# A change to a kernel

A Trainium2 kernel in raw Bass. Each change is traced through the code before it is run; then its result is given, and at the end why.

## The inputs

From the reference program:

~~~python
kernel_name = 'mk_gnn_resnorm_d1_gnn_r8_608c05'
~~~

The reference program's inputs, by name, type and shape:

~~~text
x: float32 [6250, 256]
src: int32 [200000]
dst: int32 [200000]
L0_gnn_W_gc: float32 [256, 256]
L0_gnn_b_gc: float32 [256]
L0_gnn_W_res: float32 [256, 256]
L0_gnn_b_res: float32 [256]
L0_gnn_Wg: float32 [256, 64]
L0_gnn_bg: float32 [64]
L0_gnn_w1: float32 [64, 256, 512]
L0_gnn_b1: float32 [64, 512]
L0_gnn_w2: float32 [64, 512, 256]
L0_gnn_b2: float32 [64, 256]
L0_gnn_gamma: float32 [256]
L0_gnn_beta: float32 [256]
~~~

## The kernel

This version passes the check below. Parts that the changes do not touch are left out, as marked.

~~~python
import concourse.bass as bass
from concourse import mybir
from contextlib import ExitStack
F32 = mybir.dt.float32
BF16 = mybir.dt.bfloat16
I32 = mybir.dt.int32
U32 = mybir.dt.uint32
I16 = mybir.dt.int16
ALU = mybir.AluOpType
ACT = mybir.ActivationFunctionType
AX = mybir.AxisListType
P = 128
N, D, EDGES = 6250, 256, 200000
H, EX, TOPK, CAP = 512, 64, 2, 1024
BN_EPS = LN_EPS = 1e-5
NT = -(-N // P)
LAST = N - (NT - 1) * P
NPAD = NT * P
EB = -(-EDGES // (P * P))
EFULL = EDGES // P
ETAIL = EDGES - EFULL * P
CPG = 8
COLS = EB * P
GCOLS = COLS // CPG
RING = 6
HOTS = 2
GROUPS = -(-EDGES // (P * CPG))
STEPS = -(-GROUPS // RING)
LASTQ = GROUPS - (STEPS - 1) * RING
LASTJ = -(-EDGES // P) - (GROUPS - 1) * CPG
HB = 32
HQ = 2
SLOTCH = CAP // P
SC = EX * SLOTCH
MAIN = 3
TG = 7
NB = NT // TG
PAD_SRC = NPAD - 1
PAD_DST = 50 * P
UNUSED = 1.0e6
DVE_NORMS = 4
DK, HK = D // P, H // P
LO = P
HI = NPAD // LO
HBATCH = -(-(-(-EDGES // P)) // HB)
def graph_moe_kernel(nc, x, src, dst, W_gc, b_gc, W_res, b_res, Wg, bg, w1, b1, w2, b2, gamma, beta, out):
    ctx = ExitStack()
    with ctx:
        def sb(name, shape, dt=F32):
            return ctx.enter_context(nc.sbuf_tensor(name, shape, dt))
        def sem(name):
            return ctx.enter_context(nc.semaphore(name))
        table = nc.dram_tensor("table", (NPAD, D), F32, kind="Internal").ap()
        nodes = nc.dram_tensor("nodes", (NPAD, D), F32, kind="Internal").ap()
        y2 = nc.dram_tensor("y2", (TOPK * NPAD, D), F32, kind="Internal").ap()
# ... lines 56 to 71 left out
        acc_flat = acc[:, :, :].rearrange("p t d -> p (t d)")
        raw_src = acc_flat[:, 0:COLS].bitcast(I32).rearrange("p (b e) -> p b e", e=P)
        raw_dst = acc_flat[:, COLS:2 * COLS].bitcast(I32).rearrange("p (b e) -> p b e", e=P)
        srcT = sb("srcT", [P, COLS])
        dstT = sb("dstT", [P, COLS])
        high0 = RING // 2 * CPG * (D + 1)
        stage = sb("stage", [P, high0 + CPG * P])
        ring_low = sb("ring", [P, RING // 2, CPG, D + 1])
        ring_high = stage[:, 0:high0].rearrange("p (q j r) -> p q j r", q=RING // 2, j=CPG)
        ring_idx = sb("ring_idx", [P, RING, CPG], I32)
        hot_low = sb("hot", [P, CPG, P])
        hot = (hot_low[:, :, :], stage[:, high0:high0 + CPG * P].rearrange("p (j d) -> p j d", j=CPG))
        slots = sb("slots", [P, 2, SC], I32)
        hotx = slots[:, :, :].rearrange("p a s -> p (a s)").bitcast(F32).rearrange("p (j d) -> p j d", j=CPG)
        loT = hot_low[:, :, :].rearrange("p j d -> p (j d)")[:, 0:COLS // 2].bitcast(BF16)
        hiT = slots[:, 0:2, :].rearrange("p a s -> p (a s)").bitcast(F32)[:, 0:COLS // 2].bitcast(BF16)
        dstx = sb("dstx", [P, CPG])
        dstq = sb("dstq", [P, HOTS, CPG])
        neg_tile = sb("neg_tile", [P, NT])
        neg_base = sb("neg_base", [P, GCOLS])
        mnmx = sb("mnmx", [P, 2, EB])
        rng_f = sb("rng_f", [EB, 2, P // CPG])
        rng_i = sb("rng_i", [EB, 2, P // CPG], I32)
        rng = sb("rng", [1, 2, GCOLS])
        code = sb("code", [1, GCOLS], I32)
        deg = sb("deg", [P, NT])
        rs = sb("rs", [P, NT])
        tmp = sb("tmp", [P, NT])
        mS = sb("mS", [P, D])
        xS = sb("xS", [P, D])
        tS = sb("tS", [P, 4, P])
        yS = sb("yS", [P, D])
        ytS = sb("ytS", [P, DK, P])
        lg = sb("lg", [P, EX])
        v8 = sb("v8", [P, 8])
        i8 = sb("i8", [P, 8], U32)
        i8f = sb("i8f", [P, TOPK])
        pick = sb("pick", [P, TOPK, EX], BF16)
        picked = sb("picked", [P, EX], BF16)
        taken = sb("taken", [P, EX], BF16)
        tri = sb("tri", [P, P], BF16)
        ones_b = sb("ones_b", [P, P], BF16)
        junk = sb("junk", [P, TOPK, EX], BF16)
        rk = sb("rk", [P, TOPK])
        rki = sb("rki", [P, 3, TOPK], I32)
        rkf = sb("rkf", [P, 2, TOPK])
        qs = sb("qs", [P, TOPK])
# ... lines 119 to 128 left out
        nch_f = sb("nch_f", [1, EX])
        nch_i = sb("nch_i", [1, EX], I32)
        b1r = sel[0:EX, :, :].rearrange("p k s -> p (k s)").bitcast(F32)
        b1T = sb("b1T", [P, HK, EX])
# ... lines 133 to 140 left out
        def piece(n):
            taken_to[0] += n
            return arena[:, taken_to[0] - n:taken_to[0]]
        xg = piece(2 * MAIN * D).rearrange("p (b k d) -> p b k d", b=2, k=MAIN)
        xgT = piece(MAIN * D).rearrange("p (k c r) -> p k c r", k=MAIN, c=DK)
# ... lines 146 to 153 left out
        mean, var, vroot, scale = xS, yS, tS[:, 0:DK, :].rearrange("p c r -> p (c r)"), tS[:, DK:2 * DK, :].rearrange("p c r -> p (c r)")
        xtra_idx = sb("xtra_idx", [P, 2], I32)
        stats = srcT[:, 0:TG * 6].rearrange("p (t s) -> p t s", s=6)
        mv = srcT[:, TG * 6:TG * 6 + 2 * NT].rearrange("p (t s) -> p t s", s=2)
        banks = [ctx.enter_context(nc.psum_tensor(f"bank{i}", [P, 512], F32)) for i in range(8)]
# ... lines 159 to 163 left out
        GB = TG * D
        s0 = 3 * GB
        SFX = 656
        sfx = stage[0:1, s0:s0 + 2 * SFX].rearrange("o (a g) -> o a g", a=2)
        code_f = stage[0:1, s0 + 2 * SFX:s0 + 2 * SFX + GCOLS]
        sfx_one = code[:, :].bitcast(F32)
        scaled = [home[:, b * GB:(b + 1) * GB].rearrange("p (t d) -> p t d", t=TG)
                  for home in (stage, ring_flat) for b in range(3)]
        SCALED = len(scaled)
        ini = sem("ini")
        const_p = sem("const_p")
        const_d = sem("const_d")
        src_loaded, dst_loaded, x_loaded, w_loaded = sem("src_loaded"), sem("dst_loaded"), sem("x_loaded"), sem("w_loaded")
        srch_f, dst_f = sem("srch_f"), sem("dst_f")
        tr_done, tr_copied = sem("tr_done"), sem("tr_copied")
        hots_ready, hist_mm = sem("hots_ready"), sem("hist_mm")
        mm_tr, mm_red, mm_row, nb_done = sem("mm_tr"), sem("mm_red"), sem("mm_row"), sem("nb_done")
        deg_ready, deg_sqrt, rs_ready = sem("deg_ready"), sem("deg_sqrt"), sem("rs_ready")
        h_ready = sem("h_ready")
        ha_ready, table_first, table_rest = sem("ha_ready"), sem("table_first"), sem("table_rest")
        acc_zero, numbers_ready = sem("acc_zero"), sem("numbers_ready")
        code_ready = sem("code_ready")
        idx_ready = sem("idx_ready")
        gath = [sem(f"gath{q}") for q in range(RING)]
        hot_ready, group_mm, acc_added = sem("hot_ready"), sem("group_mm"), sem("acc_added")
        high_ones = sem("high_ones")
        hotx_ready, groupx_mm = sem("hotx_ready"), sem("groupx_mm")
        nd_recip, nd_root = sem("nd_recip"), sem("nd_root")
        nd_deg, nd_sqrt, nd_in, nd_tr, nd_t = sem("nd_deg"), sem("nd_sqrt"), sem("nd_in"), sem("nd_tr"), sem("nd_t")
        nd_proj, nd_y, nd_yst, nd_ytr, nd_yt, nd_logit = (sem("nd_proj"), sem("nd_y"), sem("nd_yst"), sem("nd_ytr"),
                                                          sem("nd_yt"), sem("nd_logit"))
        nd_pick, nd_rank, nd_sel, nd_slot = sem("nd_pick"), sem("nd_rank"), sem("nd_sel"), sem("nd_slot")
        y2_zeroed = sem("y2_zeroed")
        nd_stored = sem("nd_stored")
        slots_mm, tokens_clear, slots_ready = sem("slots_mm"), sem("tokens_clear"), sem("slots_ready")
        tables_done, gb_in, gap_ready, exp_ready = sem("tables_done"), sem("gb_in"), sem("gap_ready"), sem("exp_ready")
        b1_t = sem("b1_t")
        w1_in, w2_in, b2_in = ([sem(f"{w}_in{par}") for par in range(2)] for w in ("w1", "w2", "b2"))
        gathered = [[sem(f"gathered{par}{k}") for k in range(MAIN)] for par in range(2)]
        scattered = [[sem(f"scattered{par}{k}") for k in range(MAIN)] for par in range(2)]
        tokens_t, tokens_s, w1_free = sem("tokens_t"), sem("tokens_s"), sem("w1_free")
# ... lines 205 to 209 left out
        xtra_l1, xtra_h, xtra_l2, xtra_out, xtra_scattered = (sem("xtra_l1"), sem("xtra_h"), sem("xtra_l2"), sem("xtra_out"),
                                                              sem("xtra_scattered"))
        xtra_all, pool_starts, act_starts = sem("xtra_all"), sem("pool_starts"), sem("act_starts")
        y2_in = [sem("y2_in0"), sem("y2_in1")]
        combined, mean_mm, centered, squared, sq_used, var_mm = (sem("combined"), sem("mean_mm"), sem("centered"),
                                                                 sem("squared"), sem("sq_used"), sem("var_mm"))
        var_ready, var_sqrt, lnvar_ready, lnvar_sqrt = sem("var_ready"), sem("var_sqrt"), sem("lnvar_ready"), sem("lnvar_sqrt")
        roots_ready, normed_d = sem("roots_ready"), sem("normed_d")
        normed, stored = sem("normed"), sem("stored")
        def nth(e, par):
            return e // 2 if isinstance(e, int) else (e - par) // 2
        def landed(e, par):
            return nth(e, par) * 16 + 16
        def prior_scatter(e, par):
            return nth(e, par) * 16
        def out_bank(k):
            return banks[6 + k % 2][:, 0:D]
        def ring(q):
            return ring_low[:, q, :, :] if q < RING // 2 else ring_high[:, q - RING // 2, :, :]
        iota_ps = banks[5][:, 3 * P:4 * P]
        block = ctx.enter_context(nc.Block())
        T_BANKS = (4, 5, 6, 7)
        NTR = -(-EB // 4)
        LISTS = 3
        def group_code(eng, g):
            return eng.value_load(code[0:1, bass.ds(g, 1)], min_val=0, max_val=(1 << 24) - 1)
        def field(eng, c, k):
            return nc.s_assert_within(eng.snap((c >> (6 * k)) & 63), 0, NT if k > 1 else NT - 1,
                                      skip_runtime_bounds_check_because="the tables hold tiles below NT")
        def a_tile(t):
            return nc.s_assert_within(t, 0, NT - 1, skip_runtime_bounds_check_because="the codes hold tiles below NT")
        DEPTH = 3
        def ticks_of_group(eng, c, tick):
            before = field(eng, c, 2)
            now = field(eng, c, 3)
            with eng.If(now > before):
                i = a_tile(before)
                def behind(k, stage):
                    with eng.If(i > k - 1):
                        stage(nc.s_assert_within(i - k, 0, NT - 1 - k,
                                                 skip_runtime_bounds_check_because="the branch holds it above zero"))
                tick(i, behind)
        def last_ticks(eng, tick):
            i = field(eng, group_code(eng, GROUPS - 1), 3)
            with eng.If(i < NT):
                with eng.Fori(i, NT) as t:
                    t = a_tile(t)
                    def behind(k, stage):
                        with eng.If(t > k - 1):
                            stage(nc.s_assert_within(t - k, 0, NT - 1 - k,
                                                     skip_runtime_bounds_check_because="the branch holds it above zero"))
                    tick(t, behind)
            for t in range(NT, NT + DEPTH):
                def behind(k, stage):
                    if t - k < NT:
                        stage(t - k)
                tick(None, behind)
        def inv_sqrt(dve, r, s, d):
            dve.reciprocal(r, s)
            dve.drain()
            dve.tensor_tensor(s, r, r, ALU.mult)
            dve.drain()
            dve.tensor_tensor(s, s, d, ALU.mult)
            dve.drain()
            dve.tensor_scalar(s, s, -0.5, 1.5, ALU.mult, ALU.add)
            dve.drain()
            dve.tensor_tensor(r, r, s, ALU.mult)
        @block.sync
        def _(sp):
            sp.wait_ge(ini, 1)
            for raw, edges, loaded in ((raw_src, src, src_loaded), (raw_dst, dst, dst_loaded)):
                nb = EB - 1
                sp.dma_start(raw[:, 0:nb, :], edges[0:nb * P * P].rearrange("(b r e) -> r b e", r=P, e=P)).then_inc(loaded, 16)
# ... lines 283 to 293 left out
            sp.dma_start(b1r[:, :], b1).then_inc(w_loaded, 16)
            y2v = y2.rearrange("(p r) d -> p (r d)", p=P)
            with sp.Fori(0, TOPK * NPAD // P // 2) as i:
                sp.dma_start(y2v[:, bass.ds(i * (2 * D), 2 * D)], zeros[:, :]).then_inc(y2_zeroed, 16)
            for g in range(NB):
                sp.wait_ge((h_ready, ha_ready)[g % 2], g // 2 + 1)
                tv = table[g * TG * P:(g + 1) * TG * P, :].rearrange("(t p) r -> p t r", p=P)
                sp.dma_start(tv, scaled[g % SCALED]).then_inc(table_rest if g else table_first, 16)
            def weights(e, par, first):
                if not first:
                    sp.wait_ge(w1_free, e - 1)
                sp.dma_start(w1s[:, par, :, :], w1[bass.ds(e, 1), :, :].rearrange("o (k p) h -> p (o k) h", p=P)).then_inc(w1_in[par], 16)
                if not first:
                    for k in range(MAIN):
                        sp.wait_ge(l2_done[k], e - 1)
                    sp.wait_ge(out_ready, MAIN * e - MAIN)
                sp.dma_start(w2s[:, par, :, :], w2[bass.ds(e, 1), :, :].rearrange("o (j p) d -> p (o j) d", p=P)).then_inc(w2_in[par], 16)
                sp.dma_start(b2s[:, par, :], b2[bass.ds(e, 1), :].rearrange("o d -> (o d)").partition_broadcast(P)).then_inc(b2_in[par], 16)
            sp.wait_ge(slots_mm, 1)
            weights(0, 0, True)
            weights(1, 1, True)
            sp.wait_ge(tables_done, 1)
            sp.dma_start(gb[:, 0, :], gamma.partition_broadcast(P)).then_inc(gb_in, 16)
            sp.dma_start(gb[:, 1, :], beta.partition_broadcast(P)).then_inc(gb_in, 16)
            with sp.Fori(1, EX // 2) as i:
                weights(i * 2, 0, False)
                weights(i * 2 + 1, 1, False)
            for par in range(2):
                for k in range(MAIN):
                    sp.wait_ge(scattered[par][k], 16 * EX // 2)
            sp.wait_ge(xtra_all, 1)
            for k in range(MAIN):
                sp.wait_ge(l2_done[k], EX)
            sp.wait_ge(out_ready, MAIN * EX)
            y2t = y2.rearrange("(k t p) d -> p k t d", k=TOPK, p=P)
            for g in range(NB):
                if g >= 2:
                    sp.wait_ge(combined, g - 1)
                for k in range(TOPK):
                    sp.dma_start(ybuf[:, g % 2, k, :, :], y2t[:, k, g * TG:(g + 1) * TG, :]).then_inc(y2_in[g % 2], 16)
            for g in range(NB):
                sp.wait_ge(normed, g + 1)
                if g == NB - 1:
                    sp.wait_ge(normed_d, 1)
                full = TG if g < NB - 1 else TG - 1
                r = g * TG * P
                sp.dma_start(out[r:r + full * P, :].rearrange("(t p) d -> p t d", p=P), acc[:, g * TG:g * TG + full, 0:D]).then_inc(stored, 16)
            sp.dma_start(out[(NT - 1) * P:N, :], acc[0:LAST, NT - 1, 0:D]).then_inc(stored, 16)
            sp.wait_ge(stored, 16 * (NB + 1))
        @block.gpsimd
        def _(pool):
# ... lines 345 to 354 left out
            pool.iota(hnum[:, :, :], pattern=[[NT, TOPK], [1, NT]], base=1, channel_multiplier=0,
                      allow_small_or_imprecise_dtypes=True).then_inc(const_p, 1)
            node_reg, row_reg = pool.alloc_register("last_node"), pool.alloc_register("last_row")
            pool.reg_mov(node_reg, N - 1)
            pool.reg_mov(row_reg, TOPK * NPAD - 1)
            last_node, last_row = node_reg, row_reg
            def start():
                pool.sem_inc(pool_starts, 1)
            pool.wait_ge(table_first, 16)
            pool.wait_ge(table_rest, 16 * (NB - 1))
            pool.memset(ring_low[:, :, :, D:D + 1], 1.0).then_inc(const_p, 1)
            pool.wait_ge(const_p, 7)
            def gather(it, first, final=False):
                for q in range(LASTQ if final else RING):
                    if first and q == RING // 2:
                        pool.wait_ge(code_ready, 1)
                        pool.memset(ring_high[:, :, :, D:D + 1], 1.0).then_inc(high_ones, 1)
                    pool.wait_ge(idx_ready, it * RING + (q + 1))
                    if not first:
                        pool.wait_ge(acc_added, it * RING + (q - RING + 1))
                    start()
                    for j in range(LASTJ if final and q == LASTQ - 1 else CPG):
                        pool.indirect_dma_start(
                            out=ring(q)[:, j, 0:D], out_offset=None, in_=table[:, :],
                            in_offset=bass.IndirectOffsetOnAxis(ap=ring_idx[:, q, j:j + 1], axis=0)).then_inc(gath[q], 16)
            gather(0, True)
            with pool.Fori(1, STEPS - 1) as it:
                gather(it, False)
            gather(STEPS - 1, False, True)
            pool.wait_ge(y2_zeroed, 16 * (TOPK * NPAD // P // 2))
            pool.wait_ge(acc_added, GROUPS)
            pool.memset(xg[:, :, :, :], 0.0).then_inc(tokens_clear, 1)
            pool.memset(xgx[:, :], 0.0).then_inc(tokens_clear, 1)
            pool.wait_ge(tokens_clear, 2)
            pool.wait_ge(nd_stored, 16 * NT + 16)
            pool.wait_ge(slots_ready, 1)
            def load_slots(e, par, first):
                if not first:
                    pool.wait_ge(tokens_t, e - 1)
                    start()
                for k in range(MAIN):
                    col = e * SLOTCH + k
                    pool.indirect_dma_start(
                        out=xg[:, par, k, :], out_offset=None, in_=nodes[:, :],
                        in_offset=bass.IndirectOffsetOnAxis(ap=gidx[:, col:col + 1], axis=0),
                        bounds_check=last_node, oob_is_err=False).then_inc(gathered[par][k], 16)
            def store_slots(e, par):
                for k in range(MAIN):
                    col = e * SLOTCH + k
                    pool.wait_ge(out_ready, e * MAIN + (k + 1))
                    start()
                    pool.indirect_dma_start(
                        out=y2[:, :], out_offset=bass.IndirectOffsetOnAxis(ap=sidx[:, col:col + 1], axis=0),
                        in_=outs[:, par, k, :], in_offset=None,
                        bounds_check=last_row, oob_is_err=False).then_inc(scattered[par][k], 16)
            nextra = pool.alloc_register("pool_nextra")
            pool.reg_mov(nextra, 0)
            def extra_chunks(e, nch):
                with pool.If(nch > MAIN):
                    with pool.Fori(MAIN, nch) as k:
                        col = nc.s_assert_within(k + e * SLOTCH, 0, SC - 1,
                                                 skip_runtime_bounds_check_because="no expert has more than SLOTCH chunks")
                        pool.reg_add(nextra, nextra, 1)
                        n = pool.snap(nextra, min_val=1, max_val=EX * SLOTCH)
                        pool.tensor_copy(xtra_idx[:, 0:1], gidx[:, bass.ds(col, 1)])
                        pool.tensor_copy(xtra_idx[:, 1:2], sidx[:, bass.ds(col, 1)]).then_inc(xtra_copied, 1)
                        pool.wait_ge(xtra_copied, n)
                        start()
                        pool.indirect_dma_start(
                            out=xgx[:, :], out_offset=None, in_=nodes[:, :],
                            in_offset=bass.IndirectOffsetOnAxis(ap=xtra_idx[:, 0:1], axis=0),
                            bounds_check=last_node, oob_is_err=False).then_inc(xtra_gathered, 16)
# ... lines 427 to 434 left out
            def chunks_of(e):
                return pool.value_load(nch_i[0:1, e:e + 1], min_val=1, max_val=SLOTCH)
            load_slots(0, 0, True)
            load_slots(1, 1, True)
            pool.wait_ge(tables_done, 1)
            for e in range(EX):
# ... lines 441 to 443 left out
                store_slots(e, e % 2)
            pool.sem_inc(xtra_all, 1)
        @block.scalar
        def _(act):
            act.wait_ge(const_p, 2)
            act.activation(iota_n, iota_b[:, :].unsqueeze(2).to_broadcast([P, LO, HB]), ACT.Copy).then_inc(numbers_ready, 1)
            n = 0
            for which in range(LISTS):
                target = (loT, hiT, dstT)[which]
                for c in range(NTR):
                    w = min(4, EB - 4 * c) * P
                    act.wait_ge(tr_done, n + 1)
                    act.activation(target[:, c * 512:c * 512 + w], banks[T_BANKS[n % 4]][:, 0:w], ACT.Copy).then_inc(tr_copied, 1)
                    n += 1
            act.wait_ge(srch_f, 2)
            act.wait_ge(dst_f, 1)
            for t in range(0, NT, TG):
                act.activation(acc[:, t:t + TG, :], zeros[:, 0:D + 1].unsqueeze(1).to_broadcast([P, TG, D + 1]),
                               ACT.Copy).then_inc(acc_zero, 1)
            act.wait_ge(deg_ready, 1)
            act.activation(tmp[:, :], deg[:, :], ACT.Sqrt).then_inc(deg_sqrt, 1)
            act.sem_inc(nd_stored, 16)
            act.sem_inc(nd_yst, 1)
            act.wait_ge(x_loaded, 32)
            act.wait_ge(rs_ready, 1)
            for g in range(1, NB, 2):
                for t in range(TG):
                    tile = g * TG + t
                    last = act.activation(scaled[g][:, t, :], xs[:, tile, :], ACT.Identity, scale=rs[:, tile:tile + 1])
                last.then_inc(ha_ready, 1)
            act.wait_ge(mm_red, 1)
            act.dma_start(rng[0:1, 0, :], rng_f[:, 0, :]).then_inc(mm_row, 16)
            act.dma_start(rng[0:1, 1, :], rng_f[:, 1, :]).then_inc(mm_row, 16)
            act.wait_ge(b1_t, 1)
            act.activation(b1T[:, :, :], banks[3][:, 0:HK * EX], ACT.Copy)
            act.drain()
            def indices(it, q, first):
                if not first:
                    act.wait_ge(gath[q], it * (16 * CPG))
                act.activation(ring_idx[:, q, :], srcT[:, bass.ds((it * RING + q) * CPG, CPG)], ACT.Copy).then_inc(idx_ready, 1)
            def tick(i, behind):
                if i is not None:
                    act.wait_ge(nd_deg, i + 1)
                    act.activation(mS[:, :], acc[:, bass.ds(i, 1), 0:D], ACT.Copy)
                    act.activation(xS[:, :], xs[:, bass.ds(i, 1), :], ACT.Copy).then_inc(nd_in, 1)
                    act.activation(tmp[:, bass.ds(i, 1)], deg[:, bass.ds(i, 1)], ACT.Sqrt).then_inc(nd_sqrt, 1)
                def transposed_y(t):
                    act.wait_ge(nd_ytr, t + 1)
                    act.activation(ytS[:, :, :], banks[5][:, 0:D], ACT.Copy).then_inc(nd_yt, 1)
                behind(1, transposed_y)
                if i is not None:
                    act.wait_ge(nd_tr, i + 1)
                    act.activation(tS[:, :, :], banks[3][:, :], ACT.Copy).then_inc(nd_t, 1)
                def keep_y(t):
                    act.wait_ge(nd_y, t + 1)
                    act.dma_start(nodes[bass.ds(t * P, P), :], yS[:, :]).then_inc(nd_stored, 16)
                    act.activation(acc[:, bass.ds(t, 1), 0:D], yS[:, :], ACT.Copy).then_inc(nd_yst, 1)
                behind(1, keep_y)
                if i is not None:
                    r, d, s = rs[:, bass.ds(i, 1)], deg[:, bass.ds(i, 1)], tmp[:, bass.ds(i, 1)]
                    act.wait_ge(nd_recip, i + 1)
                    act.activation(s, r, ACT.Square)
                    act.drain()
                    act.activation(s, s, ACT.Identity, scale=d)
                    act.drain()
                    act.activation(s, s, ACT.Copy, scale=-0.5, bias=1.5)
                    act.drain()
                    act.activation(r, s, ACT.Identity, scale=r).then_inc(nd_root, 1)
            LEAD = RING
            for q in range(LEAD):
                indices(0, q, True)
            act.wait_ge(code_ready, 1)
            def step(it, first):
                for q in range(RING):
                    ahead = q + LEAD
                    indices(it + ahead // RING, ahead % RING, first and ahead < RING)
                    ticks_of_group(act, group_code(act, it * RING + q), tick)
            step(0, True)
            with act.Fori(1, STEPS - 1) as it:
                step(it, False)
            it = STEPS - 1
            for q in range(LASTQ):
                ticks_of_group(act, group_code(act, it * RING + q), tick)
            last_ticks(act, tick)
            act.wait_ge(gap_ready, 1)
            act.activation(gate[:, :, 1], gate[:, :, 1], ACT.Exp).then_inc(exp_ready, 1)
            nextra = act.alloc_register("act_nextra")
            act.reg_mov(nextra, 0)
            def expert(e, first):
                act.drain()
                act.activation(b1e[:, :], b1T[:, :, bass.ds(e, 1)], ACT.Copy)
                act.drain()
                nch = act.value_load(nch_i[0:1, bass.ds(e, 1)], min_val=1, max_val=SLOTCH)
                def hidden(k):
                    for j in range(HK):
                        last = act.activation(h1[:, k, j, :], banks[2 + k][:, j * P:(j + 1) * P], ACT.Gelu,
                                              bias=b1e[:, j:j + 1])
                    last.then_inc(h1_ready[k], 1)
                for k in range(MAIN):
                    act.wait_ge(l1_done[k], e + 1)
                    if not first:
                        act.wait_ge(l2_done[k], e)
                    if k == 0:
                        hidden(k)
                    else:
                        act.sem_inc(act_starts, 1)
                        with act.If(nch > k):
                            hidden(k)
                        with act.Else():
                            act.sem_inc(h1_ready[k], 1)
                with act.If(nch > MAIN):
                    with act.Fori(MAIN, nch) as k:
                        act.reg_add(nextra, nextra, 1)
                        n = act.snap(nextra, min_val=1, max_val=EX * SLOTCH)
                        act.wait_ge(xtra_l1, n)
                        for j in range(HK):
# ... lines 560 to 562 left out
            expert(0, True)
            with act.Fori(1, EX) as e:
                expert(e, False)
            for g in range(NB):
                act.wait_ge(centered, g + 1)
                if g >= 2:
# ... lines 569 to 572 left out
            def normalise(g):
                act.wait_ge(roots_ready, g + 1)
                for t in range(TG if g < NB - 1 else TG - DVE_NORMS):
                    tile = g * TG + t
                    last = act.activation(acc[:, tile, 0:D], acc[:, tile, 0:D], ACT.Identity, bias=deg[:, tile:tile + 1],
                                          scale=rs[:, tile:tile + 1])
                last.then_inc(normed, 1)
# ... lines 580 to 586 left out
        def _(dve):
# ... lines 588 to 622 left out
            dve.wait_ge(numbers_ready, 1)
            def hist(i, first, n=HQ):
                for q in range(n):
                    if not first:
                        dve.wait_ge(hist_mm, i * HQ + (q - HQ + 1))
                    cols = bass.ds((i * HQ + q) * HB, HB)
                    dve.tensor_tensor(lo_hot[:, q, :, :], iota_n[:, 0:LO, :],
                                      loT[:, cols].unsqueeze(1).to_broadcast([P, LO, HB]), ALU.is_equal)
                    dve.tensor_tensor(hi_hot[:, q, :, :], iota_n[:, 0:HI, :],
                                      hiT[:, cols].unsqueeze(1).to_broadcast([P, HI, HB]),
                                      ALU.is_equal).then_inc(hots_ready, 1)
# ... lines 634 to 644 left out
            def scale_nodes(g):
                if g >= SCALED:
                    dve.wait_ge(table_first, 16)
                for t in range(TG):
                    tile = g * TG + t
                    last = dve.tensor_scalar(scaled[g % SCALED][:, t, :], xs[:, tile, :], rs[:, tile:tile + 1], None, ALU.mult)
                last.then_inc(h_ready, 1)
# ... lines 652 to 686 left out
            dve.drain()
            dve.tensor_copy(code[:, :], code_f[:, :]).then_inc(code_ready, 1)
            dve.wait_ge(nb_done, 1)
            dve.tensor_scalar(neg_base[:, :], banks[1][:, 0:GCOLS], -float(P), None, ALU.mult)
            dve.wait_ge(acc_zero, NB)
            dve.wait_ge(w_loaded, 16 * 7)
            dve.tensor_tensor(bias[:, :], bias[:, :], yS[:, :], ALU.add)
# ... lines 694 to 697 left out
            dve.reg_mov(extra, 0)
            def one_hots(it, q, first=False):
                g = it * RING + q
                if not (first and q < HOTS):
                    dve.wait_ge(group_mm, it * RING + (q - HOTS + 1))
                dve.tensor_scalar(dstq[:, q % HOTS, :], dstT[:, bass.ds(g * CPG, CPG)], neg_base[:, bass.ds(g, 1)], None, ALU.add)
                dve.drain()
                dve.tensor_tensor(hot[q % HOTS], iota_ps.unsqueeze(1).to_broadcast([P, CPG, P]),
                                  dstq[:, q % HOTS, :].unsqueeze(2).to_broadcast([P, CPG, P]), ALU.is_equal).then_inc(hot_ready, 1)
            def extras(g, c):
                first_tile, last_tile = field(dve, c, 0), field(dve, c, 1)
                with dve.If(last_tile > first_tile):
                    with dve.Fori(first_tile + 1, last_tile + 1) as tile:
# ... lines 711 to 716 left out
                        dve.tensor_tensor(hotx[:, :, :], iota_ps.unsqueeze(1).to_broadcast([P, CPG, P]),
                                          dstx[:, :].unsqueeze(2).to_broadcast([P, CPG, P]), ALU.is_equal).then_inc(hotx_ready, 1)
                        dve.drain()
                        dve.wait_ge(groupx_mm, n)
# ... lines 721 to 727 left out
                def project(t):
                    r = rs[:, bass.ds(t, 1)]
                    dve.wait_ge(nd_root, t + 1)
                    dve.wait_ge(nd_proj, t + 1)
                    dve.wait_ge(nd_stored, t * 16 + 16)
                    dve.wait_ge(nd_yst, t + 1)
                    dve.tensor_tensor(yS[:, :], banks[4][:, D:2 * D], bias[:, :], ALU.add)
                    dve.drain()
                    dve.scalar_tensor_tensor(yS[:, :], banks[4][:, 0:D], r, yS[:, :], ALU.mult, ALU.add).then_inc(nd_y, 1)
# ... lines 737 to 789 left out
            dve.sem_inc(nd_sel, DEPTH)
            def step(it, first, final=False):
                for q in range(LASTQ if final else RING):
                    g = it * RING + q
                    if q + 1 < (LASTQ if final else RING):
                        one_hots(it, q + 1, first)
                    elif not final:
                        one_hots(it + 1, 0)
                    c = group_code(dve, g)
                    first_tile = extras(g, c)
                    dve.drain()
                    dve.wait_ge(group_mm, g + 1)
                    dve.tensor_tensor(acc[:, bass.ds(first_tile, 1), :], acc[:, bass.ds(first_tile, 1), :],
                                      banks[q % 2][:, 0:D + 1], ALU.add).then_inc(acc_added, 1)
                    ticks_of_group(dve, c, tick)
            step(0, True)
# ... lines 806 to 848 left out
            def to_sbuf(e):
                dve.wait_ge(tokens_t, e + 1)
                dve.tensor_copy(xgT[:, 0:2, :, :], banks[0][:, :])
                dve.tensor_copy(xgT[:, 2, :, :], banks[1][:, 0:D]).then_inc(tokens_s, 1)
            nextra = dve.alloc_register("dve_nextra")
            dve.reg_mov(nextra, 0)
            def extra_chunks(e, par, nch):
                with dve.If(nch > MAIN):
                    with dve.Fori(MAIN, nch) as k:
                        dve.reg_add(nextra, nextra, 1)
                        n = dve.snap(nextra, min_val=1, max_val=EX * SLOTCH)
                        dve.wait_ge(xtra_t, n)
                        dve.tensor_copy(xgTx[:, :, :], banks[1][:, D:2 * D]).then_inc(xtra_s, 1)
                        dve.wait_ge(b2_in[par], landed(e, par))
                        dve.wait_ge(xtra_l2, n)
                        dve.tensor_tensor(outx[:, :], banks[6][:, 0:D], b2s[:, par, :], ALU.add).then_inc(xtra_out, 1)
            def expert(e, par, first, final=False):
                nch = dve.value_load(nch_i[0:1, bass.ds(e, 1)], min_val=1, max_val=SLOTCH)
                extra_chunks(e, par, nch)
                if not final:
                    to_sbuf(e + 1)
                dve.wait_ge(b2_in[par], landed(e, par))
                for k in range(MAIN):
                    dve.wait_ge(l2_done[k], e + 1)
                    if not first:
                        dve.wait_ge(scattered[par][k], prior_scatter(e, par))
                    dve.tensor_tensor(outs[:, par, k, :], out_bank(k), b2s[:, par, :], ALU.add).then_inc(out_ready, 1)
            def add_beta(g):
                xv = xs[:, g * TG:(g + 1) * TG, :]
                dve.tensor_tensor(xv, xv, gb[:, 1, :].unsqueeze(1).to_broadcast([P, TG, D]), ALU.add)
# ... lines 879 to 914 left out
            def group_roots(g):
                v, root = deg[:, g * TG:(g + 1) * TG], rs[:, g * TG:(g + 1) * TG]
                dve.wait_ge(lnvar_sqrt, g + 1)
                inv_sqrt(dve, root, tmp[:, g * TG:(g + 1) * TG], v)
                dve.drain()
                dve.scalar_tensor_tensor(v, mv[:, g * TG:(g + 1) * TG, 0], -1.0, root, ALU.mult, ALU.mult).then_inc(roots_ready, 1)
# ... lines 921 to 943 left out
        def _(pe):
# ... lines 945 to 964 left out
            last.then_inc(mm_tr, 1)
            def hist(i, first, n=HQ, final=False):
                for q in range(n):
                    pe.wait_ge(hots_ready, i * HQ + (q + 1))
                    for c in range(HB):
                        last = pe.matmul(banks[0][:, 0:HI], lo_hot[:, q, :, c], hi_hot[:, q, :, c],
                                         start=first and q == 0 and c == 0, stop=final and q == n - 1 and c == HB - 1,
                                         skip_group_check=True)
                    last.then_inc(hist_mm, 1)
# ... lines 974 to 977 left out
            pe.wait_ge(mm_row, 32)
            pe.matmul(banks[1][:, 0:GCOLS], ones[0:1, :], rng[0:1, 0, :], start=True, stop=True).then_inc(nb_done, 1)
            pe.wait_ge(code_ready, 1)
            extra = pe.alloc_register("pe_extra")
            pe.reg_mov(extra, 0)
            def multiply(bank, hots, q, done, n):
                for j in range(n):
                    last = pe.matmul(bank[:, 0:D + 1], hots[:, j, :], ring(q)[:, j, :], start=j == 0, stop=j == n - 1)
                last.then_inc(done, 1)
            def tick(i, behind):
                if i is not None:
                    pe.wait_ge(nd_deg, i + 1)
                def places(t):
                    pe.wait_ge(nd_pick, t + (DEPTH + 1))
                    pe.matmul(banks[2][:, 5 * EX:6 * EX], tri[:, :], picked[:, :], start=True, stop=False)
                    pe.matmul(banks[2][:, 5 * EX:6 * EX], ones_b[:, :], taken[:, :], start=False, stop=True).then_inc(nd_rank, 1)
                behind(2, places)
                def slots(t):
                    pe.wait_ge(nd_sel, t + (DEPTH + 1))
                    closing = isinstance(t, int) and t == NT - 1
                    for k in range(TOPK):
                        for a in range(2):
                            last = pe.matmul(banks[6 + a][:, :], lo1[:, k, a, :], sel[:, k, :], start=False,
                                             stop=closing and k == TOPK - 1, skip_group_check=True)
                    last.then_inc(nd_slot, 1)
                behind(3, slots)
                if i is not None:
                    pe.wait_ge(nd_in, i + 1)
                    for k in range(2 * DK):
                        last = pe.transpose(banks[3][:, k * P:(k + 1) * P], (mS if k < DK else xS)[:, (k % DK) * P:(k % DK + 1) * P],
                                            ident[:, :])
                    last.then_inc(nd_tr, 1)
                def transpose_y(t):
                    pe.wait_ge(nd_y, t + 1)
                    for k in range(DK):
                        last = pe.transpose(banks[5][:, k * P:(k + 1) * P], yS[:, k * P:(k + 1) * P], ident[:, :])
                    last.then_inc(nd_ytr, 1)
                behind(1, transpose_y)
                if i is not None:
                    pe.wait_ge(nd_t, i + 1)
                    for a in range(2):
                        for k in range(DK):
                            last = pe.matmul(banks[4][:, a * D:(a + 1) * D], tS[:, a * DK + k, :], (wgc, wres)[a][:, k, :],
                                             start=k == 0, stop=k == DK - 1)
                    last.then_inc(nd_proj, 1)
                def logits(t):
                    pe.wait_ge(nd_yt, t + 1)
                    for k in range(DK):
                        last = pe.matmul(banks[5][:, D:D + EX], ytS[:, k, :], wg[:, k, :], start=k == 0, stop=k == DK - 1)
                    last.then_inc(nd_logit, 1)
                behind(1, logits)
            pe.sem_inc(nd_rank, DEPTH)
            pe.sem_inc(nd_slot, DEPTH + 1)
            pe.wait_ge(w_loaded, 16 * 7)
            for j in range(HK):
                last = pe.transpose(banks[3][:, j * EX:(j + 1) * EX], b1r[:, j * P:(j + 1) * P], ident[0:EX, 0:EX])
            last.then_inc(b1_t, 1)
            zb = zeros[:, :].bitcast(BF16)
            pe.wait_ge(tr_copied, LISTS * NTR)
            for a in range(2):
                pe.matmul(banks[6 + a][:, :], zb[:, 0:P], zb[:, 0:SC], start=True, stop=False, skip_group_check=True)
            def step(it, first, final=False):
                for q in range(LASTQ if final else RING):
                    g = it * RING + q
                    c = group_code(pe, g)
                    first_tile, last_tile = field(pe, c, 0), field(pe, c, 1)
                    n = LASTJ if final and q == LASTQ - 1 else CPG
                    pe.wait_ge(gath[q], it * (16 * CPG) + 16 * n)
                    if first and q == RING // 2:
                        pe.wait_ge(high_ones, 1)
                    pe.wait_ge(hot_ready, g + 1)
                    if not (first and q < 2):
                        pe.wait_ge(acc_added, g - 1)
                    multiply(banks[q % 2], hot[q % HOTS], q, group_mm, n)
                    with pe.If(last_tile > first_tile):
                        with pe.Fori(first_tile + 1, last_tile + 1) as t:
                            pe.reg_add(extra, extra, 1)
                            seen = pe.snap(extra, min_val=1, max_val=GROUPS * NT)
                            pe.wait_ge(hotx_ready, seen)
                            multiply(banks[2], hotx, q, groupx_mm, n)
                    ticks_of_group(pe, c, tick)
            step(0, True)
            with pe.Fori(1, STEPS - 1) as it:
                step(it, False)
            step(STEPS - 1, False, True)
            last_ticks(pe, tick)
            pe.matmul(banks[5][:, 2 * P:2 * P + EX], ones_b[:, :], taken[:, :], start=True, stop=True).then_inc(slots_mm, 1)
            nextra = pe.alloc_register("pe_nextra")
            pe.reg_mov(nextra, 0)
            def transpose_tokens(e, par, lead=False):
                for k in range(MAIN):
                    pe.wait_ge(gathered[par][k], prior_scatter(e, par) + 16)
                    for c in range(DK):
                        last = pe.transpose(banks[k // 2][:, (k % 2) * D + c * P:(k % 2) * D + (c + 1) * P],
                                            xg[:, par, k, c * P:(c + 1) * P], ident[:, :])
                        if k == 0 and c == 0 and not lead:
                            last.then_inc(w1_free, 1)
                last.then_inc(tokens_t, 1)
            def first_layer(bank, par, xt, done):
                for j in range(HK):
                    for c in range(DK):
                        last = pe.matmul(bank[:, j * P:(j + 1) * P], w1s[:, par, c, j * P:(j + 1) * P], xt[:, c, :],
                                         start=c == 0, stop=c == DK - 1)
                last.then_inc(done, 1)
            def second_layer(dst, par, h, *done):
                for j in range(HK):
                    last = pe.matmul(dst, h[:, j, :], w2s[:, par, j, :], start=j == 0, stop=j == HK - 1)
                return last
            def expert(e, par, first, final=False):
                nch = pe.value_load(nch_i[0:1, bass.ds(e, 1)], min_val=1, max_val=SLOTCH)
                pe.wait_ge(w1_in[par], landed(e, par))
                pe.wait_ge(tokens_s, e + 1)
                for k in range(MAIN):
                    if k == 0:
                        first_layer(banks[2 + k], par, xgT[:, k, :, :], l1_done[k])
                    else:
                        with pe.If(nch > k):
                            first_layer(banks[2 + k], par, xgT[:, k, :, :], l1_done[k])
# ... lines 1096 to 1155 left out
_INS = ['x', 'src', 'dst', 'L0_gnn_W_gc', 'L0_gnn_b_gc', 'L0_gnn_W_res', 'L0_gnn_b_res', 'L0_gnn_Wg', 'L0_gnn_bg',
        'L0_gnn_w1', 'L0_gnn_b1', 'L0_gnn_w2', 'L0_gnn_b2', 'L0_gnn_gamma', 'L0_gnn_beta']
_OUTS = [((6250, 256), 'float32')]
def kernel(**inputs):
# ... lines 1160 to 1165 left out
    for name in _INS:
        a = _np.ascontiguousarray(inputs[name])
        arrays[f"in_{name}_dram"] = a
        args.append(nc.dram_tensor(f"in_{name}_dram", a.shape, _mybir.dt.from_np(a.dtype), kind="ExternalInput").ap())
    for i, (shape, dtype) in enumerate(_OUTS):
        dt = _mybir.dt.from_np(_np.dtype(dtype))
        args.append(nc.dram_tensor(f"out_{i}_dram", shape, dt, kind="ExternalOutput").ap())
# ... lines 1173 to 1176 left out
~~~

## The check

Each version is built for the chip and then run in the instruction-level simulator with its race detector on. The run must end, and the outputs must be finite and agree with the reference within bounds. A version can fail by a data race, a semaphore race, a deadlock, NaN or inf, wrong values, a read of memory that it has not written, or a refusal by the build. The simulator fills memory that was never written with NaN and refuses most reads of bytes that still belong to an earlier tile.

## Change 1, to the kernel above

~~~diff
--- before.py
+++ after.py
@@ -32,6 +32,10 @@
 HQ = 2
 SLOTCH = CAP // P
 SC = EX * SLOTCH
+ROW_Q = RING - 1
+BLOCK = 32
+SP_BLOCKS = 3
+ACT_ROWS = 8
 MAIN = 3
 TG = 7
 NB = NT // TG
@@ -94,6 +98,8 @@
         rng_i = sb("rng_i", [EB, 2, P // CPG], I32)
         rng = sb("rng", [1, 2, GCOLS])
         code = sb("code", [1, GCOLS], I32)
+        row_list = rng[0:1, 0, 0:P].bitcast(I32)
+        row_buf = sb("row_buf", [P, D])
         deg = sb("deg", [P, NT])
         rs = sb("rs", [P, NT])
         tmp = sb("tmp", [P, NT])
@@ -183,6 +189,9 @@
         ha_ready, table_first, table_rest = sem("ha_ready"), sem("table_first"), sem("table_rest")
         acc_zero, numbers_ready = sem("acc_zero"), sem("numbers_ready")
         code_ready = sem("code_ready")
+        listed, list_read, sp_starts = sem("listed"), sem("list_read"), sem("sp_starts")
+        rows_placed = sem("rows_placed")
+        rows_sp, rows_act = [sem(f"rows_sp{b}") for b in range(SP_BLOCKS)], sem("rows_act")
         idx_ready = sem("idx_ready")
         gath = [sem(f"gath{q}") for q in range(RING)]
         hot_ready, group_mm, acc_added = sem("hot_ready"), sem("group_mm"), sem("acc_added")
@@ -226,6 +235,16 @@
             return banks[6 + k % 2][:, 0:D]
         def ring(q):
             return ring_low[:, q, :, :] if q < RING // 2 else ring_high[:, q - RING // 2, :, :]
+        def row_of(eng, reg):
+            node = nc.s_assert_within(eng.snap(reg), 0, N - 1,
+                                      skip_runtime_bounds_check_because="the list of sources holds nodes")
+            return table[bass.ds(node, 1), :]
+        def row_home(r):
+            return row_buf[r:r + 1, :]
+        def pool_chunks(q, final):
+            if final:
+                return LASTJ if q == LASTQ - 1 else CPG
+            return CPG - 1 if q == ROW_Q else CPG
         iota_ps = banks[5][:, 3 * P:4 * P]
         block = ctx.enter_context(nc.Block())
         T_BANKS = (4, 5, 6, 7)
@@ -309,6 +328,28 @@
                     sp.wait_ge(out_ready, MAIN * e - MAIN)
                 sp.dma_start(w2s[:, par, :, :], w2[bass.ds(e, 1), :, :].rearrange("o (j p) d -> p (o j) d", p=P)).then_inc(w2_in[par], 16)
                 sp.dma_start(b2s[:, par, :], b2[bass.ds(e, 1), :].rearrange("o d -> (o d)").partition_broadcast(P)).then_inc(b2_in[par], 16)
+            row_regs = [sp.alloc_register(f"sp_row{r}") for r in range(BLOCK)]
+            def list_rows(it):
+                at = it * (RING * CPG * P) + (ROW_Q * CPG + CPG - 1) * P
+                sp.dma_start(row_list, src[bass.ds(at, P)].rearrange("(o e) -> o e", o=1)).then_inc(listed, 16)
+            def fetch_rows(it):
+                sp.wait_ge(listed, it * 16 + 16)
+                sp.sem_inc(sp_starts, 1)
+                for b in range(SP_BLOCKS):
+                    sp.load(row_regs, row_list[0:1, b * BLOCK:(b + 1) * BLOCK])
+                    for r in range(BLOCK):
+                        sp.dma_start(row_home(b * BLOCK + r), row_of(sp, row_regs[r])).then_inc(rows_sp[b], 16)
+            sp.wait_ge(code_ready, 1)
+            sp.wait_ge(nb_done, 1)
+            list_rows(0)
+            sp.wait_ge(table_first, 16)
+            sp.wait_ge(table_rest, 16 * (NB - 1))
+            fetch_rows(0)
+            with sp.Fori(1, STEPS - 1) as it:
+                sp.wait_ge(list_read, it)
+                list_rows(it)
+                sp.wait_ge(rows_placed, it)
+                fetch_rows(it)
             sp.wait_ge(slots_mm, 1)
             weights(0, 0, True)
             weights(1, 1, True)
@@ -373,7 +414,7 @@
                     if not first:
                         pool.wait_ge(acc_added, it * RING + (q - RING + 1))
                     start()
-                    for j in range(LASTJ if final and q == LASTQ - 1 else CPG):
+                    for j in range(pool_chunks(q, final)):
                         pool.indirect_dma_start(
                             out=ring(q)[:, j, 0:D], out_offset=None, in_=table[:, :],
                             in_offset=bass.IndirectOffsetOnAxis(ap=ring_idx[:, q, j:j + 1], axis=0)).then_inc(gath[q], 16)
@@ -479,7 +520,7 @@
             act.drain()
             def indices(it, q, first):
                 if not first:
-                    act.wait_ge(gath[q], it * (16 * CPG))
+                    act.wait_ge(gath[q], it * (16 * pool_chunks(q, False)))
                 act.activation(ring_idx[:, q, :], srcT[:, bass.ds((it * RING + q) * CPG, CPG)], ACT.Copy).then_inc(idx_ready, 1)
             def tick(i, behind):
                 if i is not None:
@@ -513,11 +554,41 @@
             for q in range(LEAD):
                 indices(0, q, True)
             act.wait_ge(code_ready, 1)
+            row_regs = [act.alloc_register(f"act_row{r}") for r in range(ACT_ROWS)]
+            ACT_TURNS = (P - SP_BLOCKS * BLOCK) // ACT_ROWS
+            def fetch_rows(it, turn, first):
+                r0 = SP_BLOCKS * BLOCK + turn * ACT_ROWS
+                if turn == 0:
+                    if first:
+                        act.wait_ge(table_first, 16)
+                        act.wait_ge(table_rest, 16 * (NB - 1))
+                    act.wait_ge(listed, it * 16 + 16)
+                    act.sem_inc(act_starts, 1)
+                act.load(row_regs, row_list[0:1, r0:r0 + ACT_ROWS])
+                for r in range(ACT_ROWS):
+                    act.dma_start(row_home(r0 + r), row_of(act, row_regs[r])).then_inc(rows_act, 16)
+                if turn == ACT_TURNS - 1:
+                    act.sem_inc(list_read, 1)
+            def place_rows(it, first):
+                if first:
+                    act.wait_ge(code_ready, 1)
+                else:
+                    act.wait_ge(acc_added, it * RING)
+                for b in range(SP_BLOCKS):
+                    act.wait_ge(rows_sp[b], it * (16 * BLOCK) + 16 * BLOCK)
+                by_act = 16 * ACT_ROWS * ACT_TURNS
+                act.wait_ge(rows_act, it * by_act + by_act)
+                act.sem_inc(act_starts, 1)
+                act.activation(ring(ROW_Q)[:, CPG - 1, 0:D], row_buf[:, :], ACT.Copy).then_inc(rows_placed, 1)
             def step(it, first):
                 for q in range(RING):
                     ahead = q + LEAD
                     indices(it + ahead // RING, ahead % RING, first and ahead < RING)
                     ticks_of_group(act, group_code(act, it * RING + q), tick)
+                    if q < ACT_TURNS:
+                        fetch_rows(it, q, first)
+                    elif q == ROW_Q - 1:
+                        place_rows(it, first)
             step(0, True)
             with act.Fori(1, STEPS - 1) as it:
                 step(it, False)
@@ -1042,7 +1113,10 @@
                     c = group_code(pe, g)
                     first_tile, last_tile = field(pe, c, 0), field(pe, c, 1)
                     n = LASTJ if final and q == LASTQ - 1 else CPG
-                    pe.wait_ge(gath[q], it * (16 * CPG) + 16 * n)
+                    by_pool = 16 * pool_chunks(q, False)
+                    pe.wait_ge(gath[q], it * by_pool + 16 * pool_chunks(q, final))
+                    if q == ROW_Q and not final:
+                        pe.wait_ge(rows_placed, it + 1)
                     if first and q == RING // 2:
                         pe.wait_ge(high_ones, 1)
                     pe.wait_ge(hot_ready, g + 1)
~~~

### Trace

1. The hunks in order.
   - Constants: ROW_Q=5, BLOCK=32, SP_BLOCKS=3, ACT_ROWS=8.
   - SBUF: `row_list`, an I32 view of `rng[0:1, 0, 0:P]`; new `row_buf` [128, 256] F32.
   - Semaphores: `listed`, `list_read`, `sp_starts`, `rows_placed`, three `rows_sp`, `rows_act`.
   - Helpers: `row_of`, `row_home`, `pool_chunks`.
   - SP: loads the list and fetches rows 0..95, before `weights`.
   - Pool: slot 5 gathers 7 chunks.
   - Act `indices`: the `gath` threshold follows that count.
   - Act: `fetch_rows` (rows 96..127) and `place_rows` inside `step`.
   - PE: new `gath` threshold and a `rows_placed` wait for q=5.

2. Sizes. COLS=1664, GROUPS=196, STEPS=33, LASTQ=4, LASTJ=3. The list start is `it*6144 + 6016`. Trip 0 reads edges 6016..6143, trip 16 starts at 104320, trip 31 reads 196480..196607, below 200000. The raw list is laid out as `(b r e) -> r b e` and transposed per block, so column c of the transposed list holds edges c*128..c*128+127. Column it*48+47 is chunk 7 of slot 5, so row r of the list belongs to partition r of `ring(5)[:, 7]`. The indices match.

3. Does reusing `rng` row 0 clobber a live value? SP waits `code_ready` and `nb_done` before `list_rows(0)`. `nb_done` comes from the matmul that reads `rng[0:1, 0, :]`, and that matmul waited `mm_row` 32, so both earlier DMA writes have landed. `code_ready` is the increment of the DVE copy that ends the code computation. Later readers use `banks[1]` and `code`. The reuse is ordered on the printed lines.

4. Gather counts. Slot 5 adds 112 per step. `indices(it, 5)` waits it*112: 112 at it=1, 3584 at it=32, exactly what 32 steps give. PE at q=5 waits it*112+112. Slots 0..4 keep 128 per step. The final trip has q 0..3: slot 3 waits 32*128+48, and Pool issues three chunks there. Slot 5 is not in the final trip, so no missing chunk arises.

5. Row semaphores. Each `rows_sp[b]` gets 32*16=512 per step, and `place_rows` waits 512, 1024, up to 16384. Four turns of eight rows give `rows_act` 512 per step, with the same thresholds. SP cannot add the next block before `rows_placed` reaches it, and that comes after Act's waits. Each wait needs the full total, so the completion rule for HWDGE DMAs is respected.

6. `listed` and `list_read`. SP waits 16, 32, ..., and Act waits the same at turn 0. The next list DMA waits `list_read` it, which Act raises after turn 3 of the previous step, when its last eight registers were loaded and already used by its DMAs. SP's own loads precede in its stream and feed its own DMAs. The list is not overwritten early.

7. Deadlock question. Act at step it, q=4 waits for SP's rows; SP needs `rows_placed` it from step it-1 and `list_read` it, also from step it-1. `acc_added` it*6 needs groups through 6*it-1, whose PE wait is `rows_placed` it, raised a step earlier. PE at group 6*it+5 waits `rows_placed` it+1, raised after Act's q=4 ticks, which belong to an earlier group. SP's weights come after the loop, and they waited for `slots_mm` anyway. No cycle shows.

8. Ring destination. Slot 5 chunk 7 lies at floats 5911..6167 of `stage`. `s0`=5376, so the suffix scratch and `code_f` cover 5376..6895 and overlap it. The first `place_rows` waits `code_ready`, which closes that overlap. For later trips `acc_added` it*6 means group 6*(it-1)+5 was multiplied, extras included. PE reads after `rows_placed` it+1. Column D is outside the write. This place holds.

9. Table rows. SP and Act both wait `table_first` 16 and `table_rest` 96 before their first row reads, so the table is written. Each DMA moves one row of 1 KiB into one partition; all 128 rows are filled (96 + 32) before the copy reads them. The copy is SBUF to SBUF on Act, legal. `row_buf` costs 1 KiB per partition. Thirty-two SP registers are asked for; the Trainium skill does not say how many an engine has.

10. Overwriting `row_buf`. For rows 0..95, SP has `sp.wait_ge(rows_placed, it)` before `fetch_rows(it)`: closed. What holds rows 96..127? Act's copy at step it-1, q=4 reads all of `row_buf`; at step it, q=0..3 Act issues `act.dma_start(row_home(r0 + r), ...)` into partitions 96..127. Act never waits on `rows_placed`.

11. Can another wait carry that order? Take it=1. Turn 0 waits `listed` 32, but SP issues that DMA after `list_read` 1, which Act raises at step 0, q=3, before the copy at q=4; SP's `rows_placed` wait comes after the list DMA. `indices(2, 0)` waits `gath[0]` 256; that Pool gather needs `idx_ready` 7, raised at step 0, q=0, and `acc_added` 1. Turn 3, after `indices(2, 3)`, rests on `acc_added` 4. Only group 5, that is `acc_added` 6, would imply the copy, and no such wait stands before these DMAs. The tick waits would imply it, but they sit under `eng.If(now > before)`, and 49 tiles over 196 groups leave most groups without a tick.

12. Does Act's own program order close it? The Trainium skill's PSUM page says the sequencer waits only for earlier instructions to be dispatched to the engine, not to complete. A DMA issued from Act runs on the SDMA engines, so it is not an entry in Act's datapath FIFO. `act.sem_inc(act_starts, 1)` is sequencer work and no drain; no `act.drain()` lies on the path when no tick runs. Where the kernel hands data from Pool's datapath to Pool's own DMA it goes through `xtra_copied` with a wait. So the copy's read and the next step's DMA writes of partitions 96..127 have nothing between them but issue order. Middle trips 2..31 repeat the pattern. In time the copy is short and the DMA comes after a slot or more, so wrong bytes are unlikely; the access pair is unordered all the same.

13. Weighing. Counts, indices, ring overlap, list reuse and progress hold. The one open pair is Act's copy out of `row_buf` against Act's later DMAs into its last 32 partitions, present from it=1 on any pair of groups without a tick. A detector that takes same-queue issue as order would let it through, which leaves real room for a pass. The forecast is a data race on `row_buf`.

Verdict before the run: it fails with a data race (chance of passing: 42 in 100).

### Result

The version failed with a data race.

~~~text
RaceCondition: Single-core race (core 0)
WRITE(row_buf) without proper synchronization with prior op READ(row_buf) which is Activation instruction #89, but this WRITE is only synchronized with Activation instructions through #52. The current op is SDMA packets on HWDGE queue of Activation (qActDynamicHW) engines 0 (#34 on engine 0).
Prior Instruction I-6689 : ACT Activation out=[dt.float32@stage_set+5911:[[7192, 128], [1, 256]]] in=[dt.float32@row_buf_set:[[256, 128], [1, 256]], 0, 1, 0] func=ActivationFunctionType.Copy  update:S[rows_placed]++1
Current Instruction I-6898 : ACT DMACopy out=[dt.float32@row_buf_set+24576:[[256, 1], [1, 256]], R64[Activation_bcreg0_lo:Activation_bcreg0_hi]] in=[dt.float32@table_set:R[Activation_tmp_6896][[256, 1], [1, 256]], R64[Activation_bcreg0_lo:Activation_bcreg0_hi]] queue=qActDynamicHW mode=Copy oob_is_err=True cce_op=AluOpType.bypass single_packet=False ant_dge_precooked=True  update:S[rows_act]+=16
~~~

## Trying a fix

Steps 10 to 12 found it: I-6689 is the `rows_placed` copy reading `row_buf`. I-6898, on `qActDynamicHW`, writes element 24576, which is row 96. Its order covers Activation only through #52, not #89. Act must wait for the previous step's `rows_placed` before its row DMAs.

~~~diff
--- before.py
+++ after.py
@@ -563,4 +563,6 @@
                         act.wait_ge(table_first, 16)
                         act.wait_ge(table_rest, 16 * (NB - 1))
+                    else:
+                        act.wait_ge(rows_placed, it)
                     act.wait_ge(listed, it * 16 + 16)
                     act.sem_inc(act_starts, 1)
~~~

The copy of step `it - 1` raises `rows_placed` to `it` on completion, so the wait at turn 0 orders its read before all four turns of row DMAs. That copy precedes the wait in Act's stream, so no deadlock arises. The next increment comes from Act after the wait, so the count is safe. The remaining risk is a later fault that this race hid, such as semaphore totals of 16384 or the reuse of `row_list`; both look sound. Chance of passing: 84 in 100.

The patched version passed the check.

The run confirms that ordering Act's row DMAs after the previous copy clears the reported race and that no second fault shows; the patched version was not run on a chip. The patch cures the fault. It gives up only Act's freedom to issue those DMAs, and what follows them in its stream, before the copy completes. By the code, moving SP's `rows_placed` wait above `list_rows(it)` would carry the same order through `listed`; no run tested that.

## Why change 1 failed

The deciding rule comes from the Trainium skill's PSUM page: a sequencer waits for earlier instructions to be dispatched, not completed. So issue order gives a chip no protection either; whether its DMA would overtake so short a copy is not run and unclear. Before the change there was no staging buffer here: Pool gathered slot 5's last chunk straight into the ring, behind its `acc_added` wait.

The trace in hindsight. Steps 10 to 12 decided it, and they hold. The result settles step 13's doubt: the checker does not take issue order on Act as order between a copy and a later DMA. Recounting the slot, list, semaphore and `stage` figures changes none. Step 9's doubt about thirty-two SP registers is settled for the build, which accepted them. Steps 7 and 8 stand with the patched version, which ran to its end. Step 12's remark on timing was a guess that no run tests.

To carry over. When an engine both reads a staging buffer with a compute instruction and refills it by its own DMA on the next trip, look for an order from that instruction's completion to the refill, by a direct wait, a drain or a chain of waits through other engines. A wait held by another engine for its own share of the buffer does not cover it unless the refilling engine in turn waits for something that comes after that wait.
